# A change to a kernel

A Trainium2 kernel in raw Bass. Each change is traced through the code before it is run; then its result is given, and at the end why.

## The inputs

The reference program's inputs, by name, type and shape:

~~~text
L0_attn_a_x: float32 [1, 2048, 128]
L0_attn_a_Wq: float32 [128, 128]
L0_attn_a_bq: float32 [128]
L0_attn_a_Wk: float32 [128, 128]
L0_attn_a_bk: float32 [128]
L0_attn_a_Wv: float32 [128, 128]
L0_attn_a_bv: float32 [128]
L0_attn_a_Wp: float32 [128, 128]
L0_attn_a_bp: float32 [128]
L0_attn_b_W_qkv: float32 [128, 384]
L0_attn_b_b_qkv: float32 [384]
L0_attn_b_W_out: float32 [128, 128]
L0_attn_b_b_out: float32 [128]
L0_ffn_W_r: float32 [128, 128]
L0_ffn_W_k: float32 [128, 128]
L0_ffn_W_v: float32 [128, 128]
L0_ffn_mu_r: float32 [128]
L0_ffn_mu_k: float32 [128]
~~~

## The kernel

This version passes the check below. Parts that the changes do not touch are left out, as marked.

~~~python
from contextlib import ExitStack
import numpy as np
import concourse.bass as bass
from concourse import mybir
F32 = mybir.dt.float32
BF16 = mybir.dt.bfloat16
ALU = mybir.AluOpType
ACT = mybir.ActivationFunctionType
AX_X = mybir.AxisListType.X
P = 128
S = 2048
H, HD = 16, 8
TILES = S // P
CHUNK = 512
CHUNKS = S // CHUNK
TPC = CHUNK // P
HG = 4
GROUPS = H // HG
UNITS = GROUPS * CHUNKS
STEPS = TILES
ROWS = HG * TPC
KC = S // CHUNK
LEAD = 4
LAG = 2
RING = 4
VW = HD + 1
STRIP = 32
PARTS_Q = (0, 0, 1, 0, 2, 1)
PARTS_K = (0, 1, 0, 2, 0, 1)
MROW = 64
SCALE = float(1.0 / np.sqrt(HD))
EPS = 1e-5
ROPE_BASE = 10000.0
(BQ, BK, BQ_SWAP, BK_SWAP, MU_R, MU_K, BV, BP, B_OUT, B_QKV) = range(10)
N_COLS = 6
N_ROWS = 12
def build(nc, x_in, wq, bq, wk, bk, wv, bv, wp, bp, w_qkv, b_qkv, w_out, b_out,
          w_r, w_k, w_v, mu_r, mu_k, cos_t, sin_t, zero_rows, out):
    with ExitStack() as ctx:
        def sb(name, shape, dt):
            return ctx.enter_context(nc.sbuf_tensor(name, shape, dt))
        def sem(name):
            return ctx.enter_context(nc.semaphore(name))
        psum = ctx.enter_context(nc.psum_tensor("psum", [P, 8, CHUNK], F32))
        x = sb("x", [P, TILES, P], F32)
        xnT = sb("xnT", [P, 1 + S], F32)
        attn = sb("attn", [P, TILES, P], F32)
# ... lines 48 to 51 left out
        probs = sb("probs", [P, RING, HG * CHUNK], F32)
# ... lines 53 to 56 left out
        def in_probs(slot, half):
            return probs[:, slot, half * 2 * CHUNK:(half + 1) * 2 * CHUNK].rearrange("p (b t) -> p b t", b=2)
# ... lines 59 to 67 left out
        relu = in_probs(1, 1)
        act2 = in_probs(2, 0)
        qkv = kst[:].bitcast(F32)[:, 0:TILES * 3 * P].rearrange("p (n e) -> p n e", n=TILES)
        prod = probs[:, 0:3, :]
        hs = qflat.bitcast(F32)[:, 0:TILES * H * H].rearrange("p (n e) -> p n e", n=TILES)
        he = qflat.bitcast(F32)[:, TILES * H * H:2 * TILES * H * H].rearrange("p (n e) -> p n e", n=TILES)
        ctx_raw = probs[:, 3, :].rearrange("p (n e) -> p n e", n=TILES)
        hmax = sb("hmax", [P, TPC * H], F32)
        hden = sb("hden", [P, TPC * H], F32)
        hrden = sb("hrden", [P, TPC * H], F32)
        wa = sb("wa", [P, 4, P], F32)
        wsw = sb("wsw", [P, 2, P], F32)
        wqkv = sb("wqkv", [P, 3 * P], F32)
# ... lines 81 to 87 left out
        ident = sb("ident", [P, P], F32)
# ... lines 89 to 95 left out
        mpart = sb("mpart", [P, ROWS * KC], F32)
# ... lines 97 to 100 left out
        scratch = [nc.dram_tensor("k_scratch", (3, P, S), BF16, kind="Internal").ap(),
                   nc.dram_tensor("q_scratch", (3, P, S), BF16, kind="Internal").ap()]
# ... lines 103 to 114 left out
        dve_step = sem("dve_step")
# ... lines 116 to 131 left out
        sm_ready = sem("sm_ready")
        sm_free = sem("sm_free")
        st_ready = sem("st_ready")
        exp_done = sem("exp_done")
# ... lines 136 to 140 left out
        o_done = sem("o_done")
        max_step = sem("max_step")
        max_turned = sem("max_turned")
        max_copied = sem("max_copied")
        qkv_ready = sem("qkv_ready")
        qkv_copied = sem("qkv_copied")
        hs_ready = sem("hs_ready")
        he_ready = sem("he_ready")
        ctx_ready = sem("ctx_ready")
        xb_ready = sem("xb_ready")
        op_ready = sem("op_ready")
        x_new = sem("x_new")
        mixed = sem("mixed")
# ... lines 154 to 159 left out
        MSTEPS = 6
        def turn_bank(c):
            return psum[:, c % 2, :]
        def proj_bank(n):
            return psum[:, 2 + n % 2, :]
        def swap_bank(n):
            return psum[:, 4 + n % 2, :]
        def out_bank(c):
            return psum[:, 6 + c % 2, :]
        def qkv_bank(n):
            return psum[:, 2 + n % 4, 0:3 * P]
        def st_bank(pair, jj):
            return psum[:, 2 * pair + jj, :]
        def st_pair(pair):
            return psum[:, 2 * pair:2 * pair + 2, :]
        def sm_bank(kc):
            return psum[:, 4 + kc % 2, :]
        acc = psum[:, 6, :]
        misc = psum[:, 7, :]
        misc_b = misc.bitcast(BF16)
        misc_o = misc.rearrange("p (q j e) -> p q j e", q=TPC, j=HG)
        def k_cols(unit, j, first, n):
            return kst[:, bass.ds(((unit // CHUNKS) % 2) * (HG * S) + (j * S + first), n)]
        def q_cols(unit, j, first, n):
            return qflat[:, bass.ds(((unit // CHUNKS) % 2) * (HG * S) + (unit % CHUNKS) * CHUNK + (j * S + first), n)]
        def max_row(unit, t):
            return (unit + 1, t + LEAD) if t < STEPS - LEAD else (unit + 2, t + LEAD - STEPS)
        def attention_units(eng, body):
            body(0, True, True, False)
            with eng.Fori(1, UNITS - 2) as unit:
                body(unit, True, True, True)
            body(UNITS - 2, True, False, True)
            body(UNITS - 1, False, False, True)
        block = ctx.enter_context(nc.Block())
        @block.sync
        def _(sp):
            for c in range(CHUNKS):
                src = x_in[c * CHUNK:(c + 1) * CHUNK, :].rearrange("(n p) d -> p n d", p=P)
                sp.dma_start(x[:, c * TPC:(c + 1) * TPC, :], src).then_inc(x_loaded, 16)
            for i, w in enumerate((wq, wk, wv, wp)):
                sp.dma_start(wa[:, i, :], w).then_inc(w_loaded, 16)
            sp.dma_start(wqkv[:], w_qkv).then_inc(w_loaded, 16)
            sp.dma_start(wout[:], w_out).then_inc(w_loaded, 16)
            for i, w in enumerate((w_r, w_k, w_v)):
                sp.dma_start(wf_in[:, i, :], w).then_inc(w_loaded, 16)
            sp.dma_start(cos, cos_t).then_inc(trig_loaded, 16)
            sp.dma_start(sin, sin_t).then_inc(trig_loaded, 16)
            for n in range(2 * CHUNKS):
                c, kq = n // 2, n % 2
                sp.wait_ge(lo_ready, n + 1)
                cs = slice(c * CHUNK, (c + 1) * CHUNK)
                sp.dma_start(scratch[kq][:, :, cs].rearrange("s p t -> p s t"),
                             parts[kq][:, :, cs]).then_inc(scratch_written, 16)
            sp.wait_ge(scratch_written, 2 * CHUNKS * 16)
            sp.wait_ge(zeroed, 1)
            for g in range(GROUPS):
                half = g % 2
                if g >= 2:
                    sp.wait_ge(exp_done, 2 + 2 * STEPS * CHUNKS * (g - 1))
                heads = slice(g * HG * HD, (g + 1) * HG * HD)
                kdst = kst[:].rearrange("p (a j t) -> p a j t", a=2, j=HG)
                for slot in range(len(PARTS_K)):
                    at = slice(HD * slot, HD * slot + HD)
                    sp.dma_start(kdst[at, half], scratch[0][PARTS_K[slot], heads, :].rearrange(
                        "(j d) t -> d j t", j=HG)).then_inc(stack_loading, 16)
                    sp.dma_start(qst[at, half].rearrange("p j c t -> p j (c t)"),
                                 scratch[1][PARTS_Q[slot], heads, :].rearrange(
                                     "(j d) t -> d j t", j=HG)).then_inc(stack_loading, 16)
                sp.dma_start(qst[MROW:MROW + 3, half].rearrange("p j c t -> p (j c t)").bitcast(F32),
                             zero_rows).then_inc(stack_loading, 16)
                sp.wait_ge(stack_loading, 13 * 16 * (g + 1))
                sp.sem_inc(stacks_ready, 1)
            for c in range(CHUNKS):
                sp.wait_ge(x_new, 3 * CHUNKS + c + 1)
                dst = out[c * CHUNK:(c + 1) * CHUNK, :].rearrange("(n p) d -> p n d", p=P)
                sp.dma_start(dst, x[:, c * TPC:(c + 1) * TPC, :]).then_inc(stored, 16)
            sp.wait_ge(stored, 16 * CHUNKS)
        @block.gpsimd
        def _(pool):
            def row(slot, src):
                pool.dma_start(rows[0:1, slot, :], src).then_inc(rows_loaded, 16)
# ... lines 241 to 272 left out
        def _(act):
# ... lines 274 to 283 left out
            def layer_norm(layer):
                act.wait_ge(var_ready, layer + 1)
                act.activation(std[:], veps[:], ACT.Sqrt).then_inc(std_ready, 1)
                for c in range(CHUNKS):
                    copy_turned(CHUNKS * (layer + (layer + 1) // 2) + c, c)
            def copy_turned(n, c):
                act.wait_ge(turned, n + 1)
                act.copy(xnT[:, 1 + c * CHUNK:1 + (c + 1) * CHUNK], turn_bank(c)).then_inc(turned_copied, 1)
            def split():
                for n in range(2 * CHUNKS + 1):
                    if n < 2 * CHUNKS:
                        c, kq = n // 2, n % 2
                        act.wait_ge(comb_ready, n + 1)
                        act.copy(parts[kq][:, 0, c * CHUNK:(c + 1) * CHUNK], comb[:, n % 2, :]).then_inc(hi_ready, 1)
                    if n >= 1:
                        c, kq = (n - 1) // 2, (n - 1) % 2
# ... lines 300 to 302 left out
            def copy_max(unit, half):
                act.wait_ge(max_turned, unit * 2 + (half + 1))
                act.copy(qst[MROW:MROW + 3, bass.ds((unit // CHUNKS) % 2, 1), 2 * half:2 * half + 2,
                             bass.ds(unit % CHUNKS, 1), :],
                         misc_b[MROW:MROW + 3, :].rearrange("p (a j c t) -> p a j c t", a=1, j=2, c=1)
                         ).then_inc(max_copied, 1)
            def unit_body(unit, has_next, has_second, has_before):
                for t in range(STEPS):
                    for pair in range(2):
                        act.wait_ge(st_ready, unit * 2 * STEPS + (2 * t + pair + 1))
                        if pair == 0:
                            act.wait_ge(pv_done, unit * STEPS + (t + 1))
                        act.activation(probs[:, t % RING, pair * 2 * CHUNK:(pair + 1) * 2 * CHUNK],
                                       st_pair(pair).rearrange("p a t -> p (a t)"),
                                       ACT.Exp, scale=SCALE).then_inc(exp_done, 1)
                    if t == 0 and has_before:
                        act.wait_ge(pv_done, unit * STEPS + RING)
                        act.copy(o_unit[:], acc).then_inc(o_copied, 1)
                    if has_next and t in (STEPS - 3, STEPS - 2):
                        copy_max(unit + 1, t - (STEPS - 3))
            def finish_attention(c0):
                for c in range(CHUNKS):
                    copy_turned(c0 + c, c)
            def ffn(f):
                for c in range(CHUNKS):
                    n = CHUNKS * f + c
                    act.wait_ge(rk_ready, n + 1)
                    if c >= 2:
                        act.wait_ge(x_new, CHUNKS * (2 * f + 1) + c - 1)
                        act.wait_ge(kv_ready, n - 1)
                    act.activation(gate[:, c % 2, :], proj_bank(c), ACT.Sigmoid).then_inc(gate_ready, 1)
                    act.activation(relu[:, c % 2, :], swap_bank(c), ACT.Relu).then_inc(relu_ready, 1)
                    act.wait_ge(relu_ready, n + 1)
                    act.activation(act2[:, c % 2, :], relu[:, c % 2, :], ACT.Square).then_inc(act_ready, 1)
            def head_attention():
                for c in range(CHUNKS + 1):
                    for i in range(TPC if c < CHUNKS else 0):
                        n = TPC * c + i
                        act.wait_ge(qkv_ready, n + 1)
                        act.copy(qkv[:, n, :], qkv_bank(n)).then_inc(qkv_copied, 1)
                for c in range(CHUNKS):
                    act.wait_ge(hs_ready, c + 1)
                    act.activation(he[:, c * TPC:(c + 1) * TPC, :], hs[:, c * TPC:(c + 1) * TPC, :],
                                   ACT.Exp, scale=SCALE).then_inc(he_ready, 1)
# ... lines 347 to 363 left out
        def _(dve):
            steps = [0]
            def step(ins):
                steps[0] += 1
                ins.then_inc(dve_step, 1)
                return steps[0]
# ... lines 370 to 384 left out
            def layer_norm(layer):
                for n in range(TILES):
                    if n % TPC == 0:
                        if layer == 0:
                            dve.wait_ge(x_loaded, 16 * CHUNKS)
                        else:
                            dve.wait_ge(x_new, CHUNKS * (layer - 1) + n // TPC + 1)
                    done = step(dve.bn_stats(stats[:, n, :], x[:, n, :]))
                dve.wait_ge(dve_step, done)
                for n in range(TILES):
                    done = step(dve.bn_aggr(mv[:, n, :], stats[:, n, :]))
                dve.wait_ge(dve_step, done)
                dve.tensor_scalar(veps[:], mv[:, :, 1], EPS, None, ALU.add).then_inc(var_ready, 1)
                dve.wait_ge(std_ready, layer + 1)
                done = step(dve.reciprocal(rstd[:], std[:]))
                dve.wait_ge(dve_step, done)
                for n in range(TILES):
                    last = dve.tensor_scalar(xn[:, n, :], x[:, n, :], mv[:, n, 0:1], rstd[:, n:n + 1],
                                             ALU.subtract, ALU.mult)
                    if n % TPC == TPC - 1:
                        last.then_inc(xn_ready, 1)
            def projections():
# ... lines 407 to 432 left out
                def low(n):
                    c, kq = n // 2, n % 2
                    dve.wait_ge(mid_ready, n + 1)
                    dve.tensor_tensor(parts[kq][:, 2, c * CHUNK:(c + 1) * CHUNK], resid[:, n % 2, :],
                                      parts[kq][:, 1, c * CHUNK:(c + 1) * CHUNK], ALU.subtract).then_inc(lo_ready, 1)
                dve.wait_ge(trig_loaded, 32)
                for n in range(2 * CHUNKS + 2):
# ... lines 440 to 445 left out
                    if n % 2 == 1 and n < 2 * CHUNKS:
# ... lines 447 to 449 left out
                        for i in range(TPC):
                            last = dve.tensor_tensor(
                                v_dst[:, TPC * c + i, :, :, 0:HD],
                                out_bank(c)[:, i * P:(i + 1) * P].rearrange("p (g j d) -> p g j d", g=GROUPS, j=HG),
                                bcast[:, 0, :].rearrange("p (g j d) -> p g j d", g=GROUPS, j=HG), ALU.add)
                        last.then_inc(v_used, 1)
            def take_max(unit, r, kc):
                dve.wait_ge(sm_ready, unit * ROWS * KC + (KC * r + kc + 1))
                if r == 0 and kc == 0 and not (isinstance(unit, int) and unit == 0):
                    dve.wait_ge(max_step, unit * MSTEPS - (MSTEPS - 1))
                dve.tensor_reduce(mpart[:, KC * r + kc:KC * r + kc + 1], sm_bank(kc), AX_X,
                                  ALU.max).then_inc(sm_free, 1)
            def max_parts(unit, i):
                def wait_step(k):
                    dve.wait_ge(max_step, unit * MSTEPS + k)
                if i == 0:
                    dve.wait_ge(sm_free, unit * ROWS * KC + (ROWS * KC + 2))
                    dve.tensor_reduce(nmax[:], mpart[:].rearrange("p (r k) -> p r k", k=KC), AX_X, ALU.max,
                                      negate=True).then_inc(max_step, 1)
                if i == 1:
                    wait_step(1)
                    dve.tensor_copy(nmax_p[:, :, 0], nmax[:]).then_inc(max_step, 1)
                if i == 2:
                    wait_step(2)
                    dve.tensor_tensor(nmax_r[:, 0, :], nmax[:], nmax_p[:, :, 0], ALU.subtract).then_inc(max_step, 1)
                if i == 3:
                    wait_step(3)
                    dve.tensor_copy(nmax_p[:, :, 1], nmax_r[:, 0, :]).then_inc(max_step, 1)
                if i == 4:
                    wait_step(4)
                    dve.tensor_tensor(nmax_r[:, 1, :], nmax_r[:, 0, :], nmax_p[:, :, 1],
                                      ALU.subtract).then_inc(max_step, 1)
                if i == 5:
                    wait_step(5)
                    dve.tensor_copy(nmax_p[:, :, 2], nmax_r[:, 1, :]).then_inc(max_step, 1)
            def norm_recip(unit):
                dve.wait_ge(o_turned, unit + 1)
                dve.reciprocal(rden[:].rearrange("p (q j e) -> p q j e", q=TPC, e=1),
                               misc_o[:, :, :, HD:VW]).then_inc(rden_ready, 1)
            def norm_mul(unit):
                dve.wait_ge(rden_ready, unit + 1)
                dve.tensor_tensor(
                    attn[:, bass.ds((unit % CHUNKS) * TPC, TPC), bass.ds((unit // CHUNKS) * (HG * HD), HG * HD)
                         ].rearrange("p q (j d) -> p q j d", j=HG),
                    misc_o[:, :, :, 0:HD],
                    rden[:].rearrange("p (q j e) -> p q j e", q=TPC, e=1).to_broadcast([P, TPC, HG, HD]),
                    ALU.mult).then_inc(o_done, 1)
            def unit_body(unit, has_next, has_second, has_before):
                for t in range(STEPS):
                    there = has_next if t < STEPS - LEAD else has_second
                    for kc in range(KC):
                        if there:
                            v, r = max_row(unit, t)
                            take_max(v, r, kc)
                        if has_before and t == 2 and kc == 2:
                            norm_recip(unit - 1)
                        if has_before and t == 2 and kc == 3:
                            norm_mul(unit - 1)
                        k = (t - (STEPS - LEAD)) * KC + kc + 1
                        if has_next and 0 <= k < MSTEPS:
                            max_parts(unit + 1, k)
            def attention():
                for r in range(ROWS):
                    for kc in range(KC):
                        take_max(0, r, kc)
                for i in range(MSTEPS):
                    max_parts(0, i)
                for r in range(LEAD):
                    for kc in range(KC):
                        take_max(1, r, kc)
                attention_units(dve, unit_body)
                norm_recip(UNITS - 1)
                norm_mul(UNITS - 1)
            def head_attention():
                head = qkv[:].rearrange("p n (h e) -> p n h e", h=H)
                shape = [P, H, H, HD]
                done = {}
                def products(i, kind, n):
                    buf = i % 3
                    if i >= 3:
                        dve.wait_ge(dve_step, done["sum", i - 3])
                    if kind == "qk":
                        dve.wait_ge(qkv_copied, n + 1)
                        q = head[:, n, :, 0:HD].unsqueeze(2).to_broadcast(shape)
                        k = head[:, n, :, HD:2 * HD].unsqueeze(1).to_broadcast(shape)
                        dst = prod[:, buf, :].rearrange("p (h g d) -> p h g d", h=H, g=H)
                    else:
                        if n % TPC == 0:
                            dve.wait_ge(he_ready, n // TPC + 1)
                        q = he[:, n, :].rearrange("p (h g) -> p h g", h=H).unsqueeze(2).to_broadcast([P, H, HD, H])
                        k = head[:, n, :, 2 * HD:3 * HD].rearrange("p g d -> p d g").unsqueeze(1).to_broadcast(
                            [P, H, HD, H])
                        dst = prod[:, buf, :].rearrange("p (h d g) -> p h d g", h=H, d=HD)
                    done["product", i] = step(dve.tensor_tensor(dst, q, k, ALU.mult))
                def sums(i, kind, n):
                    dve.wait_ge(dve_step, done["product", i])
                    if kind == "qk":
                        done["sum", i] = step(dve.tensor_reduce(
                            hs[:, n, :], prod[:, i % 3, :].rearrange("p (s d) -> p s d", d=HD), AX_X, ALU.add))
                    else:
                        done["sum", i] = step(dve.tensor_reduce(
                            ctx_raw[:, n, :], prod[:, i % 3, :].rearrange("p (s g) -> p s g", g=H), AX_X, ALU.add))
                def after(i, kind, n):
                    if n % TPC != TPC - 1:
                        return
                    c = n // TPC
                    tiles = slice(c * TPC, (c + 1) * TPC)
                    if kind == "qk":
                        dve.wait_ge(dve_step, done["sum", i])
                        sc = hs[:, tiles, :].rearrange("p n (h g) -> p (n h) g", h=H)
                        got = step(dve.tensor_reduce(hmax[:], sc, AX_X, ALU.max))
                        dve.wait_ge(dve_step, got)
                        dve.tensor_tensor(sc, sc, hmax[:].unsqueeze(2).to_broadcast([P, TPC * H, H]),
                                          ALU.subtract).then_inc(hs_ready, 1)
                        dve.wait_ge(hs_ready, c + 1)
                    else:
                        got = step(dve.tensor_reduce(hden[:], he[:, tiles, :].rearrange(
                            "p n (h g) -> p (n h) g", h=H), AX_X, ALU.add))
                        dve.wait_ge(dve_step, got)
                        got = step(dve.reciprocal(hrden[:], hden[:]))
                        dve.wait_ge(dve_step, got)
                        got = step(dve.tensor_tensor(
                            attn[:, tiles, :].rearrange("p n (h d) -> p (n h) d", h=H),
                            ctx_raw[:, tiles, :].rearrange("p n (h d) -> p (n h) d", h=H),
                            hrden[:].unsqueeze(2).to_broadcast([P, TPC * H, HD]), ALU.mult))
                        dve.wait_ge(dve_step, got)
                        dve.sem_inc(ctx_ready, 1)
                items = []
                for c in range(CHUNKS + 1):
                    if c < CHUNKS:
                        items += [("qk", TPC * c + i) for i in range(TPC)]
                    if c >= 1:
                        items += [("pv", TPC * (c - 1) + i) for i in range(TPC)]
                for i in range(len(items) + 1):
                    if i < len(items):
                        products(i, *items[i])
                    if i >= 1:
                        sums(i - 1, *items[i - 1])
                        after(i - 1, *items[i - 1])
            def output_projection(a):
                dve.wait_ge(xb_ready, a + 1)
                for c in range(CHUNKS):
                    dve.wait_ge(op_ready, CHUNKS * a + c + 1)
                    xc = x[:, c * TPC:(c + 1) * TPC, :].rearrange("p n d -> p (n d)")
                    dve.tensor_tensor(xc, out_bank(c), xc, ALU.add).then_inc(x_new, 1)
            def ffn(a):
                layer = 2 * a + 1
                def mixes(c):
                    dve.wait_ge(turned_copied, CHUNKS * (3 * a + 2) + c + 1)
                    if c >= 2:
                        dve.wait_ge(rk_ready, CHUNKS * a + c - 1)
                    cur = xnT[:, 1 + c * CHUNK:1 + (c + 1) * CHUNK]
                    prev = xnT[:, c * CHUNK:(c + 1) * CHUNK]
                    dve.tensor_scalar(ffn_r[:, c % 2, :], cur, cols[:, MU_R:MU_R + 1], None, ALU.mult)
                    done = step(dve.tensor_scalar(ffn_k[:, c % 2, :], cur, cols[:, MU_K:MU_K + 1], None, ALU.mult))
                    dve.wait_ge(dve_step, done)
                    dve.scalar_tensor_tensor(out=ffn_r[:, c % 2, :], in0=prev, scalar=omu[:, 0:1],
                                             in1=ffn_r[:, c % 2, :], op0=ALU.mult, op1=ALU.add)
                    dve.scalar_tensor_tensor(out=ffn_k[:, c % 2, :], in0=prev, scalar=omu[:, 1:2],
                                             in1=ffn_k[:, c % 2, :], op0=ALU.mult, op1=ALU.add).then_inc(mixed, 1)
                def gated(c):
                    dve.wait_ge(kv_ready, CHUNKS * a + c + 1)
                    dve.wait_ge(gate_ready, CHUNKS * a + c + 1)
                    done = step(dve.tensor_tensor(gate[:, c % 2, :], out_bank(c), gate[:, c % 2, :], ALU.mult))
                    dve.wait_ge(dve_step, done)
                    xc = x[:, c * TPC:(c + 1) * TPC, :].rearrange("p n d -> p (n d)")
                    dve.tensor_tensor(xc, gate[:, c % 2, :], xc, ALU.add).then_inc(x_new, 1)
                for c in range(CHUNKS + 1):
                    if c < CHUNKS:
                        mixes(c)
                    if c >= 1:
                        gated(c - 1)
# ... lines 622 to 634 left out
        def _(pe):
# ... lines 636 to 649 left out
            def turn(tile_of, n, c):
                if c >= 2:
                    pe.wait_ge(turned_copied, n - 1)
                for i in range(TPC):
                    last = pe.transpose(turn_bank(c)[:, i * P:(i + 1) * P], tile_of(TPC * c + i), ident[:])
                last.then_inc(turned, 1)
            def layer_norm(layer):
                for c in range(CHUNKS):
                    pe.wait_ge(xn_ready, CHUNKS * layer + c + 1)
                    turn(lambda i: xn[:, i, :], CHUNKS * (layer + (layer + 1) // 2) + c, c)
            def projections():
# ... lines 661 to 664 left out
                for c in range(CHUNKS):
                    pe.wait_ge(turned_copied, c + 1)
                    xc = xnT[:, 1 + c * CHUNK:1 + (c + 1) * CHUNK]
                    for kq in range(2):
# ... lines 669 to 672 left out
                        pe.matmul(swap_bank(n), wsw[:, 1 - kq, :], xc, start=True,
                                  stop=True).then_inc(proj_ready, 1)
                    if c >= 2:
                        pe.wait_ge(v_used, c - 1)
                    for i in range(TPC):
                        last = pe.matmul(out_bank(c)[:, i * P:(i + 1) * P], xc[:, i * P:(i + 1) * P], w_v,
                                         start=True, stop=True)
                    last.then_inc(v_ready, 1)
            def max_scores(unit, r, kc):
                j, qt = r // TPC, r % TPC
                pe.wait_ge(sm_free, unit * ROWS * KC + (KC * r + kc + 1))
                pe.matmul(sm_bank(kc), q_cols(unit, j, qt * P, P), k_cols(unit, j, kc * CHUNK, CHUNK),
                          start=True, stop=True).then_inc(sm_ready, 1)
            def scores(unit, t, pair):
                pe.wait_ge(exp_done, unit * 2 * STEPS + (2 * t + pair + 1))
                for jj in range(2):
                    j = 2 * pair + jj
                    last = pe.matmul(st_bank(pair, jj), k_cols(unit, j, t * P, P), q_cols(unit, j, 0, CHUNK),
                                     start=True, stop=True)
                last.then_inc(st_ready, 1)
            def product_v(unit, t):
                if t == 0:
                    pe.wait_ge(v_unit_ready, unit + 1)
                pe.wait_ge(exp_done, unit * 2 * STEPS + (2 * t + 2 + 2))
                for j in range(HG):
                    last = pe.matmul(acc[STRIP * j:STRIP * (j + 1), :], v_unit[:, t, j, :],
                                     probs[:, t % RING, j * CHUNK:(j + 1) * CHUNK],
                                     start=(t == 0), stop=(t == STEPS - 1))
                last.then_inc(pv_done, 1)
            def turn_output(unit):
                pe.wait_ge(o_copied, unit + 1)
                pe.wait_ge(o_done, unit + 1)
                for q in range(TPC):
                    last = pe.transpose(misc[:, q * P:(q + 1) * P], o_unit[:, q * P:(q + 1) * P], ident[:])
                last.then_inc(o_turned, 1)
            def turn_max(unit, half):
                if half == 0:
                    pe.wait_ge(max_step, unit * MSTEPS + MSTEPS)
                    pe.wait_ge(o_done, 1 if isinstance(unit, int) and unit < 2 else unit)
                else:
                    pe.wait_ge(max_copied, unit * 2 + 1)
                for i in range(ROWS // 2):
                    last = pe.transpose(misc_b[MROW:MROW + 3, i * P:(i + 1) * P],
                                        nmax_p[:, half * (ROWS // 2) + i, :], ident_b[:])
                last.then_inc(max_turned, 1)
            def unit_body(unit, has_next, has_second, has_before):
                pe.wait_ge(max_copied, unit * 2 + 2)
                for t in range(STEPS):
                    there = has_next if t < STEPS - LEAD else has_second
                    v, r = max_row(unit, t)
                    last_step = t == STEPS - 1
                    if t == STEPS - LEAD and has_second:
                        pe.wait_ge(stacks_ready, (unit + 2) // CHUNKS + 1)
                    scores(unit, t, 0)
                    if there:
                        max_scores(v, r, 0)
                    if last_step:
                        product_v(unit, t - LAG)
                    elif there:
                        max_scores(v, r, 1)
                    scores(unit, t, 1)
                    if last_step:
                        if there:
                            max_scores(v, r, 1)
                        product_v(unit, t - 1)
                    if there:
                        max_scores(v, r, 2)
                        max_scores(v, r, 3)
                    if t == 2 and has_before:
                        turn_output(unit - 1)
                    if has_next and t in (STEPS - 3, STEPS - 2):
                        turn_max(unit + 1, t - (STEPS - 3))
                    if last_step:
                        product_v(unit, t)
                    elif t >= LAG:
                        product_v(unit, t - LAG)
            def attention():
                pe.wait_ge(stacks_ready, 1)
                for r in range(ROWS):
                    for kc in range(KC):
                        max_scores(0, r, kc)
                for r in range(LEAD):
                    for kc in range(KC):
                        max_scores(1, r, kc)
                    if r == 1:
                        turn_max(0, 0)
                turn_max(0, 1)
                attention_units(pe, unit_body)
                turn_output(UNITS - 1)
            def head_qkv():
                for n in range(TILES):
                    pe.wait_ge(turned_copied, 3 * CHUNKS + n // TPC + 1)
                    if n >= 4:
                        pe.wait_ge(qkv_copied, n - 3)
                    first = 1 + n * P
                    pe.matmul(qkv_bank(n), xnT[:, first:first + P], wqkv[:], start=True, stop=False)
                    pe.matmul(qkv_bank(n), ones_row[:], rows[0:1, B_QKV:N_ROWS, :].rearrange("p k d -> p (k d)"),
                              start=False, stop=True).then_inc(qkv_ready, 1)
            def output_projection(a):
                if a == 0:
                    pe.wait_ge(o_done, UNITS + 1)
                for c in range(CHUNKS):
                    if a == 1:
                        pe.wait_ge(ctx_ready, c + 1)
                    turn(lambda i: attn[:, i, :], CHUNKS * (3 * a + 1) + c, c)
                for c in range(CHUNKS):
                    pe.wait_ge(turned_copied, CHUNKS * (3 * a + 1) + c + 1)
                    if c >= 2:
                        pe.wait_ge(x_new, CHUNKS * 2 * a + c - 1)
                    for i in range(TPC):
                        first = 1 + (TPC * c + i) * P
                        last = pe.matmul(out_bank(c)[:, i * P:(i + 1) * P], xnT[:, first:first + P],
                                         (wa[:, 3, :], wout[:])[a], start=True, stop=True)
                    last.then_inc(op_ready, 1)
            def ffn(a):
                def gates(c):
                    pe.wait_ge(mixed, CHUNKS * a + c + 1)
                    if c >= 2:
                        pe.wait_ge(relu_ready, CHUNKS * a + c - 1)
                    for i in range(TPC):
                        pe.matmul(proj_bank(c)[:, i * P:(i + 1) * P], ffn_r[:, c % 2, i * P:(i + 1) * P],
                                  wfT[:, 0, :], start=True, stop=True)
                    pe.matmul(swap_bank(c), wfT[:, 1, :], ffn_k[:, c % 2, :], start=True,
                              stop=True).then_inc(rk_ready, 1)
                def values(c):
                    pe.wait_ge(act_ready, CHUNKS * a + c + 1)
                    if c >= 2:
                        pe.wait_ge(x_new, CHUNKS * (2 * a + 1) + c - 1)
                    for i in range(TPC):
                        last = pe.matmul(out_bank(c)[:, i * P:(i + 1) * P], act2[:, c % 2, i * P:(i + 1) * P],
                                         wfT[:, 2, :], start=True, stop=True)
                    last.then_inc(kv_ready, 1)
                for c in range(CHUNKS + 1):
                    if c < CHUNKS:
                        gates(c)
                    if c >= 1:
                        values(c - 1)
# ... lines 810 to 812 left out
            attention()
            output_projection(0)
            layer_norm(1)
            ffn(0)
            layer_norm(2)
            head_qkv()
            output_projection(1)
            layer_norm(3)
            ffn(1)
def rope_tables():
    inv_freq = (np.float32(1.0) / np.float32(ROPE_BASE) ** (np.arange(0, HD, 2, dtype=np.float32) / np.float32(HD)))
    freqs = np.arange(S, dtype=np.float32)[:, None] * inv_freq.astype(np.float32)
    cos = np.repeat(np.cos(freqs), 2, axis=-1).T
    sin = np.repeat(np.sin(freqs), 2, axis=-1).T
    sign = np.where(np.arange(HD) % 2 == 0, np.float32(-1.0), np.float32(1.0))[:, None]
    return (np.ascontiguousarray(np.tile(cos, (H, 1)).astype(np.float32)),
            np.ascontiguousarray(np.tile(sin * sign, (H, 1)).astype(np.float32)))
COS, SIN = rope_tables()
ZERO_ROWS = np.zeros((3, HG * S // 2), np.float32)
_INS = ['L0_attn_a_x', 'L0_attn_a_Wq', 'L0_attn_a_bq', 'L0_attn_a_Wk', 'L0_attn_a_bk', 'L0_attn_a_Wv',
# ... lines 833 to 835 left out
def kernel(**inputs):
# ... lines 837 to 843 left out
    for name, a in named.items():
        arrays[f"in_{name}"] = a
        args.append(nc.dram_tensor(f"in_{name}", a.shape, mybir.dt.from_np(a.dtype), kind="ExternalInput").ap())
    args.append(nc.dram_tensor("out_x", (S, P), F32, kind="ExternalOutput").ap())
# ... lines 848 to 851 left out
~~~

## The check

Each version is built for the chip and then run in the instruction-level simulator with its race detector on. The run must end, and the outputs must be finite and agree with the reference within bounds. A version can fail by a data race, a semaphore race, a deadlock, NaN or inf, wrong values, a read of memory that it has not written, or a refusal by the build. The simulator fills memory that was never written with NaN and refuses most reads of bytes that still belong to an earlier tile.

## Change 1, to the kernel above

~~~diff
--- before.py
+++ after.py
@@ -19,7 +19,8 @@
 UNITS = GROUPS * CHUNKS
 STEPS = TILES
 ROWS = HG * TPC
-KC = S // CHUNK
+KC = 2
+KW = S // KC
 LEAD = 4
 LAG = 2
 RING = 4
@@ -71,7 +72,7 @@
         prod = probs[:, 0:3, :]
         hs = qflat.bitcast(F32)[:, 0:TILES * H * H].rearrange("p (n e) -> p n e", n=TILES)
         he = qflat.bitcast(F32)[:, TILES * H * H:2 * TILES * H * H].rearrange("p (n e) -> p n e", n=TILES)
-        ctx_raw = probs[:, 3, :].rearrange("p (n e) -> p n e", n=TILES)
+        ctx_raw = probs[:, 3, 0:CHUNK].rearrange("p (n e) -> p n e", n=TPC)
         hmax = sb("hmax", [P, TPC * H], F32)
         hden = sb("hden", [P, TPC * H], F32)
         hrden = sb("hrden", [P, TPC * H], F32)
@@ -144,6 +145,9 @@
         max_copied = sem("max_copied")
         qkv_ready = sem("qkv_ready")
         qkv_copied = sem("qkv_copied")
+        prod_ready = sem("prod_ready")
+        pe_summed = sem("pe_summed")
+        dve_summed = sem("dve_summed")
         hs_ready = sem("hs_ready")
         he_ready = sem("he_ready")
         ctx_ready = sem("ctx_ready")
@@ -168,12 +172,20 @@
             return psum[:, 6 + c % 2, :]
         def qkv_bank(n):
             return psum[:, 2 + n % 4, 0:3 * P]
-        def st_bank(pair, jj):
-            return psum[:, 2 * pair + jj, :]
-        def st_pair(pair):
-            return psum[:, 2 * pair:2 * pair + 2, :]
-        def sm_bank(kc):
-            return psum[:, 4 + kc % 2, :]
+        def hs_banks(c):
+            return psum[:, 2 + 2 * (c % 2):4 + 2 * (c % 2), :].rearrange("p b t -> p (b t)")
+        items = []
+        for c in range(CHUNKS + 1):
+            if c < CHUNKS:
+                items += [("qk", TPC * c + i) for i in range(TPC)]
+            if c >= 1:
+                items += [("pv", TPC * (c - 1) + i) for i in range(TPC)]
+        def summed_by_dve(kind, n):
+            return kind == "pv" and n // TPC == CHUNKS - 1
+        def st_bank(j):
+            return psum[:, j % 2, :]
+        def sm_banks(kc):
+            return psum[:, 2 + 2 * kc:4 + 2 * kc, :].rearrange("p b t -> p (b t)")
         acc = psum[:, 6, :]
         misc = psum[:, 7, :]
         misc_b = misc.bitcast(BF16)
@@ -215,7 +227,7 @@
             for g in range(GROUPS):
                 half = g % 2
                 if g >= 2:
-                    sp.wait_ge(exp_done, 2 + 2 * STEPS * CHUNKS * (g - 1))
+                    sp.wait_ge(exp_done, 2 + HG * STEPS * CHUNKS * (g - 1))
                 heads = slice(g * HG * HD, (g + 1) * HG * HD)
                 kdst = kst[:].rearrange("p (a j t) -> p a j t", a=2, j=HG)
                 for slot in range(len(PARTS_K)):
@@ -308,12 +320,11 @@
                          ).then_inc(max_copied, 1)
             def unit_body(unit, has_next, has_second, has_before):
                 for t in range(STEPS):
-                    for pair in range(2):
-                        act.wait_ge(st_ready, unit * 2 * STEPS + (2 * t + pair + 1))
-                        if pair == 0:
+                    for j in range(HG):
+                        act.wait_ge(st_ready, unit * HG * STEPS + (HG * t + j + 1))
+                        if j == 0:
                             act.wait_ge(pv_done, unit * STEPS + (t + 1))
-                        act.activation(probs[:, t % RING, pair * 2 * CHUNK:(pair + 1) * 2 * CHUNK],
-                                       st_pair(pair).rearrange("p a t -> p (a t)"),
+                        act.activation(probs[:, t % RING, j * CHUNK:(j + 1) * CHUNK], st_bank(j),
                                        ACT.Exp, scale=SCALE).then_inc(exp_done, 1)
                     if t == 0 and has_before:
                         act.wait_ge(pv_done, unit * STEPS + RING)
@@ -457,7 +468,7 @@
                 dve.wait_ge(sm_ready, unit * ROWS * KC + (KC * r + kc + 1))
                 if r == 0 and kc == 0 and not (isinstance(unit, int) and unit == 0):
                     dve.wait_ge(max_step, unit * MSTEPS - (MSTEPS - 1))
-                dve.tensor_reduce(mpart[:, KC * r + kc:KC * r + kc + 1], sm_bank(kc), AX_X,
+                dve.tensor_reduce(mpart[:, KC * r + kc:KC * r + kc + 1], sm_banks(kc), AX_X,
                                   ALU.max).then_inc(sm_free, 1)
             def max_parts(unit, i):
                 def wait_step(k):
@@ -501,13 +512,14 @@
                         if there:
                             v, r = max_row(unit, t)
                             take_max(v, r, kc)
-                        if has_before and t == 2 and kc == 2:
+                        if has_before and t == 2 and kc == 0:
                             norm_recip(unit - 1)
-                        if has_before and t == 2 and kc == 3:
+                        if has_before and t == 2 and kc == 1:
                             norm_mul(unit - 1)
                         k = (t - (STEPS - LEAD)) * KC + kc + 1
-                        if has_next and 0 <= k < MSTEPS:
-                            max_parts(unit + 1, k)
+                        if has_next and 0 <= k < MSTEPS // 2:
+                            max_parts(unit + 1, 2 * k)
+                            max_parts(unit + 1, 2 * k + 1)
             def attention():
                 for r in range(ROWS):
                     for kc in range(KC):
@@ -521,71 +533,74 @@
                 norm_recip(UNITS - 1)
                 norm_mul(UNITS - 1)
             def head_attention():
-                head = qkv[:].rearrange("p n (h e) -> p n h e", h=H)
-                shape = [P, H, H, HD]
+                head = qkv.rearrange("p n (h e) -> p n h e", h=H)
                 done = {}
+                def wait_summed(i):
+                    if summed_by_dve(*items[i]):
+                        dve.wait_ge(dve_summed, i + 1 - (len(items) - TPC))
+                    else:
+                        dve.wait_ge(pe_summed, i + 1)
                 def products(i, kind, n):
                     buf = i % 3
                     if i >= 3:
-                        dve.wait_ge(dve_step, done["sum", i - 3])
+                        wait_summed(i - 3)
                     if kind == "qk":
                         dve.wait_ge(qkv_copied, n + 1)
-                        q = head[:, n, :, 0:HD].unsqueeze(2).to_broadcast(shape)
-                        k = head[:, n, :, HD:2 * HD].unsqueeze(1).to_broadcast(shape)
-                        dst = prod[:, buf, :].rearrange("p (h g d) -> p h g d", h=H, g=H)
+                        shape = [P, HD, H, H]
+                        in0 = head[:, n, :, 0:HD].rearrange("p h d -> p d h").unsqueeze(3).to_broadcast(shape)
+                        in1 = head[:, n, :, HD:2 * HD].rearrange("p g d -> p d g").unsqueeze(2).to_broadcast(shape)
+                        dst = prod[:, buf, :].rearrange("p (d h g) -> p d h g", h=H, g=H)
                     else:
                         if n % TPC == 0:
                             dve.wait_ge(he_ready, n // TPC + 1)
-                        q = he[:, n, :].rearrange("p (h g) -> p h g", h=H).unsqueeze(2).to_broadcast([P, H, HD, H])
-                        k = head[:, n, :, 2 * HD:3 * HD].rearrange("p g d -> p d g").unsqueeze(1).to_broadcast(
-                            [P, H, HD, H])
-                        dst = prod[:, buf, :].rearrange("p (h d g) -> p h d g", h=H, d=HD)
-                    done["product", i] = step(dve.tensor_tensor(dst, q, k, ALU.mult))
+                        shape = [P, H, H, HD]
+                        in0 = he[:, n, :].rearrange("p (h g) -> p g h", h=H).unsqueeze(3).to_broadcast(shape)
+                        in1 = head[:, n, :, 2 * HD:3 * HD].unsqueeze(2).to_broadcast(shape)
+                        dst = prod[:, buf, :].rearrange("p (g h d) -> p g h d", g=H, h=H)
+                    dve.tensor_tensor(dst, in0, in1, ALU.mult).then_inc(prod_ready, 1)
                 def sums(i, kind, n):
-                    dve.wait_ge(dve_step, done["product", i])
-                    if kind == "qk":
-                        done["sum", i] = step(dve.tensor_reduce(
-                            hs[:, n, :], prod[:, i % 3, :].rearrange("p (s d) -> p s d", d=HD), AX_X, ALU.add))
-                    else:
-                        done["sum", i] = step(dve.tensor_reduce(
-                            ctx_raw[:, n, :], prod[:, i % 3, :].rearrange("p (s g) -> p s g", g=H), AX_X, ALU.add))
-                def after(i, kind, n):
-                    if n % TPC != TPC - 1:
-                        return
-                    c = n // TPC
-                    tiles = slice(c * TPC, (c + 1) * TPC)
-                    if kind == "qk":
-                        dve.wait_ge(dve_step, done["sum", i])
-                        sc = hs[:, tiles, :].rearrange("p n (h g) -> p (n h) g", h=H)
-                        got = step(dve.tensor_reduce(hmax[:], sc, AX_X, ALU.max))
-                        dve.wait_ge(dve_step, got)
-                        dve.tensor_tensor(sc, sc, hmax[:].unsqueeze(2).to_broadcast([P, TPC * H, H]),
-                                          ALU.subtract).then_inc(hs_ready, 1)
-                        dve.wait_ge(hs_ready, c + 1)
-                    else:
-                        got = step(dve.tensor_reduce(hden[:], he[:, tiles, :].rearrange(
-                            "p n (h g) -> p (n h) g", h=H), AX_X, ALU.add))
-                        dve.wait_ge(dve_step, got)
-                        got = step(dve.reciprocal(hrden[:], hden[:]))
-                        dve.wait_ge(dve_step, got)
-                        got = step(dve.tensor_tensor(
-                            attn[:, tiles, :].rearrange("p n (h d) -> p (n h) d", h=H),
-                            ctx_raw[:, tiles, :].rearrange("p n (h d) -> p (n h) d", h=H),
-                            hrden[:].unsqueeze(2).to_broadcast([P, TPC * H, HD]), ALU.mult))
-                        dve.wait_ge(dve_step, got)
-                        dve.sem_inc(ctx_ready, 1)
-                items = []
-                for c in range(CHUNKS + 1):
-                    if c < CHUNKS:
-                        items += [("qk", TPC * c + i) for i in range(TPC)]
+                    dve.wait_ge(prod_ready, i + 1)
+                    dve.tensor_reduce(ctx_raw[:, n % TPC, :], prod[:, i % 3, :].rearrange("p (g s) -> p s g", g=H),
+                                      AX_X, ALU.add).then_inc(dve_summed, 1)
+                def shift(i, c):
+                    wait_summed(i)
+                    sc = hs_banks(c).rearrange("p (s g) -> p s g", g=H)
+                    got = step(dve.tensor_reduce(hmax[:], sc, AX_X, ALU.max))
+                    dve.wait_ge(dve_step, got)
+                    dve.tensor_tensor(hs[:, c * TPC:(c + 1) * TPC, :].rearrange("p n (h g) -> p (n h) g", h=H), sc,
+                                      hmax[:].unsqueeze(2).to_broadcast([P, TPC * H, H]),
+                                      ALU.subtract).then_inc(hs_ready, 1)
+                def denominators(c):
+                    dve.wait_ge(he_ready, c + 1)
                     if c >= 1:
-                        items += [("pv", TPC * (c - 1) + i) for i in range(TPC)]
-                for i in range(len(items) + 1):
+                        dve.wait_ge(ctx_ready, c)
+                    got = step(dve.tensor_reduce(hden[:], he[:, c * TPC:(c + 1) * TPC, :].rearrange(
+                        "p n (h g) -> p (n h) g", h=H), AX_X, ALU.add))
+                    dve.wait_ge(dve_step, got)
+                    done[c] = step(dve.reciprocal(hrden[:], hden[:]))
+                def divide(i, c):
+                    wait_summed(i)
+                    dve.wait_ge(dve_step, done[c])
+                    raw = ctx_raw.rearrange("p n d -> p (n d)") if summed_by_dve("pv", TPC * c) else out_bank(c)
+                    dve.tensor_tensor(attn[:, c * TPC:(c + 1) * TPC, :].rearrange("p n (h d) -> p (n h) d", h=H),
+                                      raw.rearrange("p (s d) -> p s d", d=HD),
+                                      hrden[:].unsqueeze(2).to_broadcast([P, TPC * H, HD]),
+                                      ALU.mult).then_inc(ctx_ready, 1)
+                for i in range(len(items) + 2):
                     if i < len(items):
                         products(i, *items[i])
-                    if i >= 1:
+                        if i >= 1 and summed_by_dve(*items[i - 1]):
+                            sums(i - 1, *items[i - 1])
+                    if i == len(items):
                         sums(i - 1, *items[i - 1])
-                        after(i - 1, *items[i - 1])
+                    kind, n = items[i - 2] if i >= 2 else (None, 0)
+                    if n % TPC == TPC - 1:
+                        if kind == "qk":
+                            shift(i - 2, n // TPC)
+                        else:
+                            divide(i - 2, n // TPC)
+                    if i < len(items) and items[i][0] == "pv" and items[i][1] % TPC == TPC - 1:
+                        denominators(items[i][1] // TPC)
             def output_projection(a):
                 dve.wait_ge(xb_ready, a + 1)
                 for c in range(CHUNKS):
@@ -681,19 +696,18 @@
             def max_scores(unit, r, kc):
                 j, qt = r // TPC, r % TPC
                 pe.wait_ge(sm_free, unit * ROWS * KC + (KC * r + kc + 1))
-                pe.matmul(sm_bank(kc), q_cols(unit, j, qt * P, P), k_cols(unit, j, kc * CHUNK, CHUNK),
-                          start=True, stop=True).then_inc(sm_ready, 1)
-            def scores(unit, t, pair):
-                pe.wait_ge(exp_done, unit * 2 * STEPS + (2 * t + pair + 1))
-                for jj in range(2):
-                    j = 2 * pair + jj
-                    last = pe.matmul(st_bank(pair, jj), k_cols(unit, j, t * P, P), q_cols(unit, j, 0, CHUNK),
-                                     start=True, stop=True)
-                last.then_inc(st_ready, 1)
+                for i in range(KW // CHUNK):
+                    last = pe.matmul(sm_banks(kc)[:, i * CHUNK:(i + 1) * CHUNK], q_cols(unit, j, qt * P, P),
+                                     k_cols(unit, j, kc * KW + i * CHUNK, CHUNK), start=True, stop=True)
+                last.then_inc(sm_ready, 1)
+            def scores(unit, t, j):
+                pe.wait_ge(exp_done, unit * HG * STEPS + (HG * t + j + 1))
+                pe.matmul(st_bank(j), k_cols(unit, j, t * P, P), q_cols(unit, j, 0, CHUNK),
+                          start=True, stop=True).then_inc(st_ready, 1)
             def product_v(unit, t):
                 if t == 0:
                     pe.wait_ge(v_unit_ready, unit + 1)
-                pe.wait_ge(exp_done, unit * 2 * STEPS + (2 * t + 2 + 2))
+                pe.wait_ge(exp_done, unit * HG * STEPS + (HG * (t + 1) + 2))
                 for j in range(HG):
                     last = pe.matmul(acc[STRIP * j:STRIP * (j + 1), :], v_unit[:, t, j, :],
                                      probs[:, t % RING, j * CHUNK:(j + 1) * CHUNK],
@@ -720,32 +734,24 @@
                 for t in range(STEPS):
                     there = has_next if t < STEPS - LEAD else has_second
                     v, r = max_row(unit, t)
-                    last_step = t == STEPS - 1
                     if t == STEPS - LEAD and has_second:
                         pe.wait_ge(stacks_ready, (unit + 2) // CHUNKS + 1)
-                    scores(unit, t, 0)
                     if there:
                         max_scores(v, r, 0)
-                    if last_step:
-                        product_v(unit, t - LAG)
-                    elif there:
+                    scores(unit, t, 0)
+                    scores(unit, t, 1)
+                    if there:
                         max_scores(v, r, 1)
-                    scores(unit, t, 1)
-                    if last_step:
-                        if there:
-                            max_scores(v, r, 1)
-                        product_v(unit, t - 1)
-                    if there:
-                        max_scores(v, r, 2)
-                        max_scores(v, r, 3)
-                    if t == 2 and has_before:
+                    if t == LAG and has_before:
                         turn_output(unit - 1)
                     if has_next and t in (STEPS - 3, STEPS - 2):
                         turn_max(unit + 1, t - (STEPS - 3))
-                    if last_step:
-                        product_v(unit, t)
-                    elif t >= LAG:
+                    if t >= LAG:
                         product_v(unit, t - LAG)
+                    scores(unit, t, 2)
+                    scores(unit, t, 3)
+                for t in range(STEPS - LAG, STEPS):
+                    product_v(unit, t)
             def attention():
                 pe.wait_ge(stacks_ready, 1)
                 for r in range(ROWS):
@@ -768,6 +774,25 @@
                     pe.matmul(qkv_bank(n), xnT[:, first:first + P], wqkv[:], start=True, stop=False)
                     pe.matmul(qkv_bank(n), ones_row[:], rows[0:1, B_QKV:N_ROWS, :].rearrange("p k d -> p (k d)"),
                               start=False, stop=True).then_inc(qkv_ready, 1)
+            def head_sums():
+                for i, (kind, n) in enumerate(items):
+                    if summed_by_dve(kind, n):
+                        continue
+                    c = n // TPC
+                    if kind == "qk":
+                        if n % TPC == 0 and c >= 2:
+                            pe.wait_ge(hs_ready, c - 1)
+                        dst, terms = hs_banks(c)[:, (n % TPC) * H * H:(n % TPC + 1) * H * H], HD
+                    else:
+                        if n % TPC == 0 and c >= 2:
+                            pe.wait_ge(ctx_ready, c - 1)
+                        dst, terms = out_bank(c)[:, (n % TPC) * P:(n % TPC + 1) * P], H
+                    pe.wait_ge(prod_ready, i + 1)
+                    w = H * H * HD // terms
+                    for k in range(terms):
+                        last = pe.matmul(dst, ident[:], prod[:, i % 3, k * w:(k + 1) * w],
+                                         start=(k == 0), stop=(k == terms - 1))
+                    last.then_inc(pe_summed, 1)
             def output_projection(a):
                 if a == 0:
                     pe.wait_ge(o_done, UNITS + 1)
@@ -816,6 +841,8 @@
             ffn(0)
             layer_norm(2)
             head_qkv()
+            pe.wait_ge(qkv_copied, TILES)
+            head_sums()
             output_projection(1)
             layer_norm(3)
             ffn(1)
~~~

### Trace

1. The hunks in order.
 - Constants: `KC = 2`, `KW = 1024`. This resizes `mpart` to 32 columns.
 - `ctx_raw` shrinks to `probs[:, 3, 0:CHUNK]`, 4 tiles of 128.
 - New semaphores `prod_ready`, `pe_summed`, `dve_summed`.
 - New bank helpers: `hs_banks` (2-3 or 4-5), `st_bank(j)` (0-1), `sm_banks(kc)` (2-3, 4-5); `items` is hoisted, with `summed_by_dve`.
 - SP: the `exp_done` threshold uses `HG`.
 - ACT: one exp per head instead of per pair.
 - DVE `take_max` reduces 1024 columns; the norms move to kc 0 and 1 of t = 2; `max_parts` runs two at a time.
 - DVE `head_attention` is rewritten: the products have a new layout, and PE does most sums.
 - PE: `max_scores` issues two matmuls, `scores` one per head; `product_v` threshold; new unit order; new `head_sums`, called after `pe.wait_ge(qkv_copied, TILES)`.

2. `exp_done` base. In the passing code the third `scores` waits for 3 and reuses the first pair's banks, and SP's threshold begins `2 +`, so the base is 2 (the increment itself is left out). New: `scores(0,0,0)` waits 1, `(0,0,1)` 2, `(0,0,2)` 3, which is exp (0,0) done, and it overwrites bank 0, which that exp read. Middle, unit 5, t=7, j=1: 320+28+2=350, so 348 exps are done, the last being (7-1, j=3), which read bank 1. First of the next unit: 64(u+1)+1, so exp (15, j=2) is done, bank 0. Each wait matches its bank.

3. `product_v(u,t)` waits `64u + 4(t+1) + 2`, meaning all four exps of t. SP at g=2 waits 2+4·16·4=258: all exps of units 0 to 3. `scores` of those units fed those exps, and their `max_scores` were issued earlier on PE, whose matmuls complete in order. The overwritten stack half is free.

4. Do `sm_banks` collide with older tenants of banks 2-3? Projections used `proj_bank` 2-3 and `swap_bank` 4-5. Attention begins with `pe.wait_ge(stacks_ready, 1)`, after `scratch_written` for all chunks, hence after every `lo_ready`, which follows the combination of all projection results. Banks 0-1 were read out by `copy_turned`, and projections waited for `turned_copied` of all four chunks. No overlap remains.

5. `sm_free` base 2 by the same reading: wait `32u+2r+kc+1`. The third `max_scores` (r=1, kc=0) waits 3, the reduce of banks 2-3 done. Two matmuls of 512 columns each stay within one bank, and the increment rides on the later one. `tensor_reduce` over 1024 columns reads two banks; the advanced-details page of the Trainium skill says trn2 lets one instruction read multiple PSUM banks.

6. `max_parts`: `k=(t-12)*2+kc+1`. t=11, kc=1 gives 0: parts 0 and 1, right after `take_max(u+1, 15, 1)`. Its wait 32(u+1)+34 counts all 32 reduces of unit u+1 and no later ones. t=12 kc=0 gives k=1: parts 2, 3; kc=1 gives 4, 5. k=3 is rejected, so all six run once. Can `take_max(u+2,0,0)` at t=12 overwrite `mpart` too early? It waits 6(u+2)-5 = 6(u+1)+1, the completion of part 0, already issued. `nmax_p` is rewritten at t=11, after `sm_ready` of matmuls that PE issued after the previous `turn_max`; those transposes are complete.

7. Does the new PE order deadlock? PE per t: max 0, scores 0, 1, max 1, `turn_output` at t=2, `turn_max` at 13 and 14, `product_v(t-2)`, scores 2, 3.
 - ACT's exp of t needs pv(t-4), issued at step t-2.
 - `turn_output(u-1)` needs `o_copied`; ACT copies after its t=0 exps and all previous pv, which PE issued at the end of the previous unit.
 - DVE's `norm_recip` at t=2 kc=0 needs `o_turned`; before it PE needs `sm_free` of t=1 kc=1 for max 1. DVE has passed that.
 - `turn_max` half 0 at t=13 needs parts 4, 5, issued at t=12. Half 1 at t=14 needs `copy_max` after the exps of t=13, whose scores are all issued at t=13.
 - `max_copied` for half 1 follows the exps of t=14, also issued before the next unit.
 No cycle.

8. Accumulator: `product_v(u,0)` runs at t=2 after `turn_output(u-1)`, which waits for `o_copied`, so bank 6 is not cleared early. The tail `for t in range(STEPS - LAG, STEPS)` gives pv 14 and 15; pv 0 to 13 are inside. The total is 16 per unit, so `pv_done` counts hold.

9. Head item list: 32 items. qk c0 0-3, qk c1 4-7, pv c0 8-11, qk c2 12-15, pv c1 16-19, qk c3 20-23, pv c2 24-27, pv c3 28-31. Only 28-31 are summed by DVE. Buffer reuse: products(3) waits `pe_summed` 1; products(30) waits 28; products(31) waits `dve_summed` ≥ 1, and `sums(28)` was issued at i=29. sums 28, 29, 30 come at i=29, 30, 31; sums 31 at i=32. `divide(31,3)` at i=33 waits 4. No missing or doubled sum.

10. Layouts. qk: product is (d h g), w=2048/8=256; 8 matmuls add d, leaving (h g). pv: (g h d), w=128, 16 terms, leaving (h d). `in0` strides (1, 24, 0) and `in1` (1, 0, 24) match [d,h,g]; `he` (1, 16, 0) and v (24, 0, 1) match [g,h,d]. All have three free dims. `sums` reads "(g s) -> s g", right for the same layout. The identity as stationary leaves partitions unchanged.

11. Does a second tile's `start` in the same bank spoil the first? Two qk tiles share a bank. By the PSUM page of the Trainium skill, the first matmul clears bits, not data, over the bank; the first tile's group is already finished, so its sum stays.

12. Bank reuse in the head. c=0 and 1 use banks 2-5 after `qkv_copied` 16; ACT does all 16 copies before any he wait. c=2 waits `hs_ready` 1 (shift(0), issued at i=5), c=3 waits 2 (i=9). pv c=2 writes bank 6 after `ctx_ready` 1 (divide at i=13). Banks 6-7 before that were read by `gated`, ahead of layer norm 2. `output_projection(1)` waits `ctx_ready` 1 to 4 before writing banks 6-7, so divide's reads are over.

13. Removed waits: the DVE wait on `hs_ready` after the subtract guarded `hmax`. shift(1) at i=9 follows products(8), which waited `he_ready` 1, which ACT raises after `hs_ready` 1. shift(2) at 17 and shift(3) at 25 are covered by products 16 and 24. `hden` and `hrden`: `denominators(c)` at i=11, 19, 27, 31 waits `ctx_ready` c, raised by divides at 13, 21, 29; each is issued earlier. Divide waits `done[c]` for the reciprocal.

14. Head deadlock: pv c0 at i=8 needs `he_ready` 1, shift at 5; pv c1 at 16 needs shift at 9; pv c2 at 24 needs 17; pv c3 at 28 needs 25. Each shift needs a PE sum whose product was issued two trips earlier. All progress.

15. Operands: shift and the PE-summed divides have one PSUM input plus an SBUF broadcast; all start at partition 0. fp32 matmuls with fp32 operands already exist in `head_qkv`. `prod` and `ctx_raw` lie in `probs`, whose relu and act2 tenants were finished before `qkv_ready`. Space shrinks.

16. Weighing: no fault was found. The riskiest new access is PE reading `prod` while DVE refills three buffers, closed by `wait_summed(i - 3)`. The hidden base increments of `exp_done` and `sm_free` are inferred from the passing code's waits, and both bases still fit. The forecast is a pass.

Verdict before the run: it passes the check (chance of passing: 88 in 100).

### Result

The version passed the check.

## Why change 1 passed

A near version failed with a semaphore race:

~~~text
SemaphoreRace: DVE (I-2123) waits for semaphore $145 prod_summed >= 28, which can be met by DVE (I-2121) (incremented it to 28) and also by PE (I-5072) (incremented it to 29): on hardware the wait may pass after either.
~~~

From that version to this one:

~~~diff
--- before.py
+++ after.py
@@ -147,5 +147,6 @@
         qkv_copied = sem("qkv_copied")
         prod_ready = sem("prod_ready")
-        prod_summed = sem("prod_summed")
+        pe_summed = sem("pe_summed")
+        dve_summed = sem("dve_summed")
         hs_ready = sem("hs_ready")
         he_ready = sem("he_ready")
@@ -535,8 +536,13 @@
                 head = qkv.rearrange("p n (h e) -> p n h e", h=H)
                 done = {}
+                def wait_summed(i):
+                    if summed_by_dve(*items[i]):
+                        dve.wait_ge(dve_summed, i + 1 - (len(items) - TPC))
+                    else:
+                        dve.wait_ge(pe_summed, i + 1)
                 def products(i, kind, n):
                     buf = i % 3
                     if i >= 3:
-                        dve.wait_ge(prod_summed, i - 2)
+                        wait_summed(i - 3)
                     if kind == "qk":
                         dve.wait_ge(qkv_copied, n + 1)
@@ -556,7 +562,7 @@
                     dve.wait_ge(prod_ready, i + 1)
                     dve.tensor_reduce(ctx_raw[:, n % TPC, :], prod[:, i % 3, :].rearrange("p (g s) -> p s g", g=H),
-                                      AX_X, ALU.add).then_inc(prod_summed, 1)
+                                      AX_X, ALU.add).then_inc(dve_summed, 1)
                 def shift(i, c):
-                    dve.wait_ge(prod_summed, i + 1)
+                    wait_summed(i)
                     sc = hs_banks(c).rearrange("p (s g) -> p s g", g=H)
                     got = step(dve.tensor_reduce(hmax[:], sc, AX_X, ALU.max))
@@ -574,5 +580,5 @@
                     done[c] = step(dve.reciprocal(hrden[:], hden[:]))
                 def divide(i, c):
-                    dve.wait_ge(prod_summed, i + 1)
+                    wait_summed(i)
                     dve.wait_ge(dve_step, done[c])
                     raw = ctx_raw.rearrange("p n d -> p (n d)") if summed_by_dve("pv", TPC * c) else out_bank(c)
@@ -787,5 +793,5 @@
                         last = pe.matmul(dst, ident[:], prod[:, i % 3, k * w:(k + 1) * w],
                                          start=(k == 0), stop=(k == terms - 1))
-                    last.then_inc(prod_summed, 1)
+                    last.then_inc(pe_summed, 1)
             def output_projection(a):
                 if a == 0:
~~~

The tightest place is trip i = 29 of the DVE loop. `sums(28)` is issued first, then `divide(27, 2)`, which needs PE's sum of item 27. PE sums items 0 to 27 and DVE sums 28 to 31, and no wait on DVE puts `sums(28)` after PE's item 27: it waits only for `prod_ready`. What keeps it right is `dve.wait_ge(pe_summed, i + 1)` in `wait_summed`, here 28, a count that only PE raises. DVE's own sums count on `dve_summed`, where `divide(31, 3)` waits for 4.

The near version put both engines on `prod_summed`. With PE at 27, DVE's reduce could make it 28 and PE's item 27 then 29, which are the message's numbers. The wait named is likely that of `divide(27, 2)`, since I-2123 follows I-2121 closely and the next wait for 28, in `products(30)`, comes a trip later. Passing early, the divide would read `out_bank(2)` while PE still accumulates there (not run).

The deciding rule comes from the message: a wait must not be one that an increment it does not count can meet.

On a chip. No chip run of this version is shown, and a pass in the simulator leaves that open.

The trace in hindsight. Step 9 decided it: it recounted items 0 to 27 on `pe_summed` and 28 to 31 on `dve_summed`, and matched `products(30)` to 28 and `divide(31,3)` to 4. It did not set `sums(28)` against `divide(27, 2)` within trip 29, the place where one shared count fails; step 16 named only the refill of `prod`, which the same `wait_summed` closes. Steps 2 and 5 inferred the starting counts of `exp_done` and `sm_free` from the passing code's waits, because the increments are left out; the pass agrees with both. It also leaves no deadlock in the orders of steps 7 and 14, as far as the simulator shows.

To carry over. When work is split between two engines and a reader waits for a count of finished items, check whether each increment that the wait does not count is ordered after the wait or after the increments that it counts; if one is ordered after neither, order it, or give each engine's items a semaphore of their own.
